# A change to a kernel

A Trainium2 kernel in raw Bass. Each change is traced through the code before it is run; then its result is given, and at the end why.

## The inputs

The reference program's inputs, by name, type and shape:

~~~text
x: float32 [3125, 256]
src: int32 [53125]
dst: int32 [53125]
edge_type_200: int32 [53125]
edge_weight: float32 [53125]
L0_gnn_Ws: float32 [4, 256, 64]
L0_gnn_bs: float32 [4, 64]
L0_gnn_aw: float32 [4, 129]
L0_gnn_ab: float32 [4]
L0_ffn_gate_w: float32 [256, 16]
L0_ffn_gate_b: float32 [16]
L0_ffn_w1: float32 [16, 256, 512]
L0_ffn_w2: float32 [16, 256, 512]
L0_ffn_w3: float32 [16, 512, 256]
L1_gnn_rel_emb: float32 [200, 256]
L1_gnn_weight_neighbor: float32 [256, 256]
L1_gnn_a: float32 [768, 1]
L1_gnn_W3: float32 [768, 768]
L1_gnn_loop_weight: float32 [256, 256]
L1_gnn_evolve_loop_weight: float32 [256, 256]
L1_ffn_attention_mask: float32 [8, 1, 1, 256]
L1_ffn_wr: float32 [256, 1]
L1_ffn_br: float32 [1]
L1_ffn_w1: float32 [256, 1024]
L1_ffn_b1: float32 [1024]
L1_ffn_w2: float32 [1024, 256]
L1_ffn_b2: float32 [256]
~~~

## The kernel

This version passes the check below. Parts that the changes do not touch are left out, as marked.

~~~python
# ... lines 1 to 6 stand in the diff
BF16 = mybir.dt.bfloat16
I32 = mybir.dt.int32
U32 = mybir.dt.uint32
I16 = mybir.dt.int16
ACT = mybir.ActivationFunctionType
AX = mybir.AxisListType
N, D, E, H, O = 3125, 256, 53125, 4, 64
NT = 200
P, NB = 125, 25
EC = E // P
EH = (E + 127) // 128 * 128
SL = 18
WIN = SL * 128
EP = E + WIN
NCH = NB * SL
# ... lines 22 to 25 left out
NX, HID = 16, 512
# ... lines 27 to 30 left out
FH = 1024
ST = (KSEL + 127) // 128
RH = 2 + 2 * D
RW = RH + D + 2
# ... lines 35 to 37 left out
class Lane:
    def __init__(self, sem):
        self.sem, self.count, self.ops, self.seen = sem, 0, [], {}
# ... lines 41 to 48 left out
    def sig(self, fn, *tickets):
        self.wait(*tickets)
        self.ops.append(lambda e: fn(e).then_inc(self.sem, 1))
        self.count += 1
        return self.sem, self.count
    def dma(self, slot, fn, *tickets):
        self.wait(*tickets)
        self.ops.append(lambda e: fn(e).then_inc(slot.sem, 16))
        slot.count += 16
        return slot.sem, slot.count
    @property
    def last(self):
        return self.sem, self.count
# ... lines 62 to 67 left out
    def guard(self, test, emit):
        at = self.count
        ops = self.collect(emit)
        self.ops.append(("if", test, ops, at, self.count - at))
    def run(self, e):
        def play(ops):
            for f in ops:
                if not isinstance(f, tuple):
                    f(e)
                elif f[0] == "if":
                    _, test, inner, at, signals = f
# ... lines 79 to 86 left out
                else:
                    _, turns, index, inner = f
# ... lines 89 to 102 left out
class Slot:
    def __init__(self, sem):
        self.sem, self.count = sem, 0
    @property
    def last(self):
        return self.sem, self.count
def gnn_ffn_kernel(nc, x, src, dst, etype, elem, Ws, bs, aw, ab, gate_w, gate_b, w1, w2, w3, rel, wn, a, W3,
                   loop_w, evolve_w, wr, br, fw1, fb1, fw2, fb2, out):
    ctx = ExitStack()
    with ctx:
        names = [0]
        def sb(scope, shape, dt, parts=None):
            names[0] += 1
            return scope.enter_context(nc.sbuf_tensor(f"t{names[0]}", list(shape), dt))
        def dram(name, shape, dt):
            return nc.dram_tensor(name, list(shape), dt).ap()
        def sem(name):
            return ctx.enter_context(nc.semaphore(name))
        PE, AC, DV, PO, SP = [Lane(sem(f"s_{n}")) for n in ("pe", "act", "dve", "pool", "sp")]
# ... lines 122 to 128 left out
        def weave(*gens):
            gens = list(gens)
            while gens:
                gens = [g for g in gens if next(g, gens) is not gens]
        def meet(*but):
            tickets = [q.last for q in lanes + [PX] + slots if q.count and q not in but]
            for q in lanes:
                q.wait(*tickets)
        class Slow:
            def __init__(self, name, start, turn):
# ... lines 139 to 143 left out
                first = Lane(sem(f"s_{name}_v")), Lane(sem(f"s_{name}_sp"))
                done = sem(f"s_{name}_done")
                ready = start(*first, own[0])
                def emit():
                    for q in self.qs:
                        q.ops.append(lambda e, q=q: (e.wait_ge(done, index[id(e)] + 1), e.sem_inc(q.spare, 1)))
                    turn(self.qs, own[1:], self.add, lambda e: index[id(e)])
                    self.qs[3].do(lambda e: e.sem_inc(done, 1), self.add.last)
                emit()
                for x in self.qs + own[1:] + [self.add]:
                    step[x.sem] = x.count
                for q, mine in zip(lanes, self.qs):
                    ops = [o for f, l in zip(first, (DV, SP)) if l is q for o in f.ops]
# ... lines 157 to 161 left out
        banks = [psum[:, i, :] for i in range(8)]
        def ts(q, out_, in_, s1, s2, op0, op1, *w, accum=None):
            kw = dict(accum_out=accum) if accum is not None else {}
            if op1 is None:
                return q.sig(lambda e: e.tensor_scalar(out_, in_, s1, None, op0, **kw), *w)
            return q.sig(lambda e: e.tensor_scalar(out_, in_, s1, s2, op0, op1, **kw), *w)
        def tt(q, out_, a_, b_, op, *w):
            return q.sig(lambda e: e.tensor_tensor(out_, a_, b_, op), *w)
        def stt(q, out_, a_, s, b_, op0, op1, *w, accum=None):
            kw = dict(accum_out=accum) if accum is not None else {}
            return q.sig(lambda e: e.scalar_tensor_tensor(out=out_, in0=a_, scalar=s, in1=b_, op0=op0, op1=op1, **kw), *w)
        def cp(q, out_, in_, *w):
            if q is AC:
                return q.sig(lambda e: e.activation(out_, in_, ACT.Copy), *w)
            return q.sig(lambda e: e.tensor_copy(out_, in_), *w)
        def act(out_, in_, func, *w, **kw):
            return AC.sig(lambda e: e.activation(out_, in_, func, **kw), *w)
# ... lines 179 to 184 left out
        def mm(out_, l, r, first, lastm, *w, sig=True, q=PE):
            fn = lambda e: e.matmul(out_, l, r, start=first, stop=lastm, skip_group_check=True)
            return q.sig(fn, *w) if sig else q.do(fn, *w)
# ... lines 188 to 199 left out
        class Ring:
            def __init__(self, tiles):
                self.tiles, self.used = tiles, []
            def dot(self, width, a_, s, b_, op0, op1, *w, accum):
                i, k = len(self.used), len(self.tiles)
                self.used.append(stt(DV, self.tiles[i % k][0:a_.shape[0], 0:width], a_, s, b_, op0, op1,
                                     *w, self.used[i - k] if i >= k else None, accum=accum))
                return self.used[-1]
        def floor_div(q, out_, in_, d, *w):
            t = ts(q, out_, in_, 0.5, 1.0 / d, ALU.add, ALU.mult, *w)
            t = ts(q, out_, out_, -0.5, MAGIC, ALU.add, ALU.add, t)
            return ts(q, out_, out_, MAGIC, None, ALU.subtract, None, t)
# ... lines 212 to 236 left out
        PO.sig(lambda e: e.affine_select(out=ident[:], in_=ident[:], compare_op=ALU.not_equal, fill=1.0, base=0,
                                         pattern=[[-1, 128]], channel_multiplier=1), t)
        PO.sig(lambda e: e.affine_select(out=tri_ge[:], in_=ones[:], compare_op=ALU.is_ge, fill=0.0, base=0,
                                         pattern=[[-1, 128]], channel_multiplier=1), t)
        PO.sig(lambda e: e.affine_select(out=tri_lt[:], in_=ones[:], compare_op=ALU.is_gt, fill=0.0, base=0,
                                         pattern=[[1, 128]], channel_multiplier=-1), t)
        PO.sig(lambda e: e.iota(iota_i[:], [[1, 128]], base=0, channel_multiplier=0))
        PO.sig(lambda e: e.iota(pidx_i[:], [[0, 1]], base=0, channel_multiplier=1))
        PO.sig(lambda e: e.iota(node_i[:], [[P, NB]], base=0, channel_multiplier=1))
        PO.sig(lambda e: e.iota(pat_i[:], [[P, NB]], base=0, channel_multiplier=0))
# ... lines 247 to 253 left out
        x_sb = sb(ctx, [P, NB, D], F32)
        src_c = sb(ctx, [128, NCH], F32)
        dst_c = sb(ctx, [128, NCH], F32)
        et_c = sb(ctx, [128, NCH], F32)
# ... lines 258 to 262 left out
        mv = sb(ctx, [P, NB, 2], F32)
        var = sb(ctx, [P, NB], F32)
        rstd = sb(ctx, [P, NB], F32)
        nscr = sb(ctx, [P, NB], F32)
        nbias = sb(ctx, [P, NB], F32)
        def rsqrt_steps(y, v, scr, *w):
# ... lines 269 to 272 left out
            for _ in range(3):
                t = tt(DV, scr, y, y, ALU.mult, t)
                yield t
                t = stt(DV, scr, scr, -0.5, v, ALU.mult, ALU.mult, t)
                yield t
                t = stt(DV, y, scr, 1.5, y, ALU.add, ALU.mult, t)
# ... lines 279 to 281 left out
        def stats(xs, mv, var, rstd, scr, bn, *w):
# ... lines 283 to 286 left out
            for i in range(k):
                DV.sig(lambda e, i=i: e.bn_aggr(mv[:, i, :], bn[:, i, :]), t)
            t = ts(DV, var, mv[:, :, 1], 1e-5, None, ALU.add, None, DV.last)
            return rsqrt(rstd, var, scr, t)
        wn_sb = sb(ctx, [128, 2, D], F32)
        rel_sb = sb(ctx, [100, 2, D], F32)
        fb1_sb = sb(ctx, [128, FH // 128], F32)
        fb2_b = sb(ctx, [128, D], F32)
        wr_b = sb(ctx, [128, D], F32)
        br_b = sb(ctx, [128, 1], F32)
        wsd = sb(ctx, [128, 3, D], F32)
        hrs = sb(ctx, [128, NCH], F32)
# ... lines 299 to 303 left out
        iota_h = sb(ctx, [128, 128], BF16)
# ... lines 305 to 308 left out
        el_c = sb(L0, [128, NCH], F32)
# ... lines 310 to 313 left out
        ce = sb(L0, [128, NCH, H], F32)
        hib = sb(L0, [128, NCH], F32)
        sdst = sb(L0, [128, NCH], F32)
# ... lines 317 to 340 left out
        def load_x(g):
            return load(SP, s_x[g], x_sb[:, 5 * g:5 * g + 5, :], x_v[:, 5 * g:5 * g + 5, :])
# ... lines 343 to 366 left out
        def scores_of_weights():
# ... lines 368 to 378 left out
            for h in range(H):
                for k in range(2):
                    mm(banks[4][:, 8 * k + 2 * h:8 * k + 2 * h + 2], wT[:, 2 * h + k, :], awT[:, 0:2, h], True, True, t, sig=False)
                t1 = mm(banks[4][0:1, 16 + 2 * h:18 + 2 * h], awT[:, 2, h:h + 1], awT[:, 0:2, h], True, True)
# ... lines 383 to 388 left out
            E_["bsa"] = mm(banks[6][:, 0:H], ones[0:1, :], bsa[:, 2, :], True, True, t)
# ... lines 390 to 404 left out
        sel = sb(L0a, [NB, NCH], F32)
# ... lines 406 to 412 left out
        vmask = sb(L0a, [128, NCH], F32)
# ... lines 414 to 421 left out
        PO.sig(lambda e: e.iota(b2304_i[:], [[0, 1]], base=0, channel_multiplier=WIN))
        PO.sig(lambda e: e.iota(woff_i[:], [[90 * 128, 5]], base=0, channel_multiplier=128))
        PO.sig(lambda e: e.iota(lim_i[:], [[P, NB]], base=P, channel_multiplier=0))
# ... lines 425 to 428 left out
        t = PO.sig(lambda e: e.affine_select(out=sel[:], in_=ones[0:NB, 0:1].broadcast_to([NB, NCH]),
                                             compare_op=ALU.is_ge, fill=0.0, base=0,
                                             pattern=[[1, NCH]], channel_multiplier=-SL), PO.last)
        t_wcon = PO.sig(lambda e: e.affine_select(out=sel[:], in_=sel[:], compare_op=ALU.is_ge, fill=0.0, base=SL - 1,
                                                  pattern=[[-1, NCH]], channel_multiplier=SL), t)
# ... lines 434 to 466 left out
        def edges():
            cp(DV, row16[:, 0, :], dst_i[:], t_dst)
            fill(DV, cnt[:], 0.0)
            used, first = [], DV.last
            for b in range(1, NB):
                used.append(ts(DV, junk[:, b % 4, :], row16[:, 0, :], float(P * b), 0.0, ALU.is_lt, ALU.add, first,
                               used[b - 5] if b >= 5 else None, accum=cnt[0:P, b:b + 1]))
# ... lines 474 to 486 left out
            t1 = mm(banks[7][0:NB, 0:1], cnt[0:P, 0:NB], ones[0:P, 0:1], True, True, t_cnt, t_const)
            t2 = mm(banks[7][:, 32:64], ones[0:P, :], cnt[0:P, :], True, True)
# ... lines 489 to 492 left out
            t = ts(DV, lo_t[:], lo_t[:], MAGIC, None, ALU.subtract, None, t)
            yield
            t3 = tt(DV, stc[:], banks[7][0:NB, 0:1], b2304[:], ALU.subtract, t1, t2, t_wcon)
            t6 = cp(DV, st_f[:], banks[7][:, 32:64], t2)
            for i in range(5):
                t4 = mm(banks[5][0:90, i:i + 1], sel[:, 90 * i:90 * i + 90], stc[:], True, True, t3, t_wcon)
# ... lines 499 to 507 left out
            t = stt(DV, row16[:, 2, :], lo_t[:], -float(P), rec[:, :, 0], ALU.mult, ALU.add, t, t_rc)
# ... lines 509 to 514 left out
            t8 = tt(DV, wide[0:1, 0:NB - 1], st_f[0:1, 1:NB], st_f[0:1, 0:NB - 1], ALU.subtract, t6)
# ... lines 516 to 523 left out
            t9 = stt(DV, more_i[:], more_f[:, 0, :], 0.0625, more_f[:, 1, :], ALU.mult, ALU.mult, t9)
# ... lines 525 to 530 left out
            t8 = mm(banks[7][:, 304:305], ones[0:1, :], wide[0:1, 27:28], True, True, t8, t3, t6)
# ... lines 532 to 542 left out
            while len(t_tr) < 10:
# ... lines 544 to 566 left out
            t = ts(DV, hib[:], hib[:], MAGIC, float(P), ALU.subtract, ALU.mult, t)
# ... lines 568 to 570 left out
            E_["sd"] = stt(DV, sdst[:], src_c[:], dump[:, 0:1], vmask[:], ALU.subtract, ALU.mult, t2, t_dump)
# ... lines 572 to 578 left out
        def norms(g, xn_g, *w):
# ... lines 580 to 599 left out
        def shift(b):
            t_xn.append(act(xn[:, b % 4, :], x_sb[:, b, :], ACT.Identity, t_nb[b // 5], t_tr[b - 4] if b >= 4 else None,
                            scale=rstd[:, b:b + 1], bias=nb0[:, b:b + 1]))
        def turn(b):
# ... lines 604 to 641 left out
        chain = edges()
        for _ in range(5):
# ... lines 644 to 729 left out
        S = sb(L0, [128, 8, FW], F32)
# ... lines 731 to 747 left out
        def near(b, k):
            p = b % 2
            w = slice(k * WIN // NEAR, (k + 1) * WIN // NEAR)
            T["near", b, k] = act(gap[:, k % 2, :], rows[:, p, 0, w], ACT.Abs, T["row", b, 0], t_nn, T.get("ohd'%d" % (k % 2)),
                                  bias=nnode[:, b:b + 1])
            T["ohd", b, k] = act(ohd[:, p, w], gap[:, k % 2, :], ACT.Relu, T["near", b, k], T.get(("G", SL * b - SL - 1)),
                                 bias=1.0, scale=-1.0)
# ... lines 755 to 767 left out
        def prep(q):
            b, j0, n = subs[q]
            p = b % 2
            def equal(j):
                c = j - b * SL
                T["eq", j] = stt(DV, eq[:, j % 20, :], rsrc[:, p, 128 * c:128 * c + 128], src_c[:, j:j + 1], tri_ge[:],
                                 ALU.is_equal, ALU.mult, T["row", b, 2], T.get(("S", j - 20)), t_const, tc, accum=ecnt[:, j:j + 1])
# ... lines 775 to 794 left out
        def table(q):
            b, j0, n = subs[q]
            for i in range(n):
                c = j0 + i - b * SL
                for k in range(3):
                    T["T", q] = mm(banks[7][:, 100 * i:100 * i + 100], ohl[:, b % 2, 128 * c:128 * c + 128],
                                   tab[:, k, :], k == 0, k == 2, T["ohl", b], t_tab, T.get(("tm", q - 1)),
                                   sig=(i == n - 1 and k == 2))
        def feats(j):
            b, c = j // SL, j % SL
            for k, f in enumerate((f_hi, f_lo)):
                T["G", j] = mm(banks[j % 4][:, 0:GW], ohd[:, b % 2, 128 * c:128 * c + 128], f[:, b, :], k == 0, k == 1,
                               T["ohd", b, (128 * c + 127) * NEAR // WIN], t_fl[-1], t_fh[-1], E_["ones"], T.get(("vals", j - 4)), sig=(k == 1))
        def score(j):
# ... lines 809 to 812 left out
            T["w", j] = T["w", j + 1] = act(zw[:, j // 2 % 3, 1], zw[:, j // 2 % 3, 0], ACT.Exp, T["z", j], T.get(("vals", j - 5)),
                                            scale=-0.05)
        def weigh(j):
            v = lambda ap: ap.rearrange("p (h o) -> p h o", h=H)
            T["vals", j] = stt(DV, v(vals[:, j % 3, :]), zw[:, j // 2 % 3, 1, j % 2, :].unsqueeze(2).broadcast_to([128, H, O + 1]), 1.0,
                               v(banks[j % 4][:, 0:FW]), ALU.min, ALU.mult, T["w", j], T["G", j], T.get(("S", j - 3)))
        def merge(j):
            T["S", j] = mm(banks[4 + j % 3][:, 0:FW], eq[:, j % 20, :], vals[:, j % 3, :], True, True, T["vals", j], T["eq", j],
                           T.get(("Sc", j - 3)))
        def add(j):
# ... lines 823 to 832 left out
            if j == NCH - 1:
                T["add", j] = landed(NB - 1, s_last0)
        load(SP, s_wl, fb2_b[:], fb2.rearrange("(o d) -> o d", o=1).broadcast_to([128, D]))
        load(SP, s_wl, wr_b[:], wr.rearrange("d o -> o d").broadcast_to([128, D]))
# ... lines 837 to 849 left out
        for j in range(NCH):
            q, i, n = chunk_sub[j]
            if j + 3 < NCH:
# ... lines 853 to 860 left out
            if j % 2 == 0 and j + 3 < NCH:
# ... lines 862 to 868 left out
        t_sums = [s.last for s in s_add] + [T["add", NCH - 1]]
        meet()
        L0.close()
        LB = ctx.enter_context(ExitStack())
        lw = sb(LB, [128, 2, 2 * D], F32)
# ... lines 874 to 900 left out
        oh = big(2, NX, NB)
# ... lines 902 to 927 left out
        t_rep, t_half, t_sum, t_nb1, t_xn, t_tr, t_xT, t_lm, t_lg, t_xl, t_oh = [[] for _ in range(11)]
        fill(PO, keep[:], 1.0)
        t_keep = fill(PO, keep[:, :, 0:1], 0.0, PO.last)
        PO.sig(lambda e: e.iota(dest_i[:], [[0, 2], [P, NB]], base=1, channel_multiplier=1))
        PO.sig(lambda e: e.iota(spare_i[:], [[0, MT]], base=N + 1, channel_multiplier=1))
# ... lines 933 to 945 left out
        def sum_up(g):
# ... lines 947 to 959 left out
            xg = x_sb[:, 5 * g:5 * g + 5, :].rearrange("p k (h o) -> p k h o", h=H)
            t_sum.append(tt(DV, xg, xg, h4[:, :, :, 0:O], ALU.add, t))
        def moments1(g, t_in, t_out):
            s5 = slice(5 * g, 5 * g + 5)
            for i in range(5):
                t = DV.sig(lambda e, i=i: e.bn_stats(bn[:, i, :], x_sb[:, 5 * g + i, :]), t_in[g],
                           t_out[g - 1] if g else None)
                yield
            for i in range(5):
                DV.sig(lambda e, i=i: e.bn_aggr(mv[:, 5 * g + i, :], bn[:, i, :]), t)
                yield
            t = ts(DV, var[:, s5], mv[:, s5, 1], 1e-5, None, ALU.add, None, DV.last)
            yield
            for t in rsqrt_steps(rstd[:, s5], var[:, s5], nscr[:, s5], t):
                yield
            t_out.append(stt(DV, nbias[:, s5], mv[:, s5, 0], -1.0, rstd[:, s5], ALU.mult, ALU.mult, t))
        def norm1(g):
            p = g % 2
            for b in range(5 * g, 5 * g + 7):
                if b < 5 * g + 5:
                    t_xn.append(act(xn1[:, p, b - 5 * g, :], x_sb[:, b, :], ACT.Identity, t_nb1[g], t_tr[5 * g - 6] if g >= 2 else None,
                                    t_xl[g - 2] if g >= 2 else None, scale=rstd[:, b:b + 1], bias=nbias[:, b:b + 1]))
# ... lines 982 to 985 left out
            load(SP, s_x1, d_x2[625 * g:625 * g + 625].rearrange("(k p) d -> p k d", p=P), x_sb[:, 5 * g:5 * g + 5, :], t_sum[g])
# ... lines 987 to 994 left out
        def gate(b):
            g, i = b // 5, b % 5
            for k in range(2):
                t = mm(banks[3 + g % 3][0:P, NX * i:NX * i + NX], xT1[:, b % 3, k, :], gw[:, k, :], k == 0, k == 1, t_xT[b], t_gw,
                       t_lg[g - 3] if g >= 3 else None, sig=(k == 1))
            t_lm.append(t)
        def choose(g):
            for _ in range(6):
# ... lines 1003 to 1012 left out
            t = tt(DV, lg, lg, be(mx[:, s5]), ALU.subtract, t)
# ... lines 1014 to 1033 left out
            for k in range(2):
                t = tt(DV, oh[:, k, :, s5], ie, ef[:, k, s5].unsqueeze(1).broadcast_to([P, NX, 5]), ALU.is_equal, t2)
# ... lines 1036 to 1039 left out
            t_oh.append(tt(DV, both[:, :, s5], oh[:, 0, :, s5], oh[:, 1, :, s5], ALU.add, t))
# ... lines 1041 to 1058 left out
        load(SP, s_lw, lw[:, :, 0:D], loop_w.rearrange("(k p) d -> p k d", p=128))
        t_lw = load(SP, s_lw, lw[:, :, D:2 * D], evolve_w.rearrange("(k p) d -> p k d", p=128))
# ... lines 1061 to 1063 left out
        t1 = mm(banks[0][0:P, 0:NX], tri_lt[0:P, 0:P], tot[:], True, True, t_tot, t_xT[-1])
        t2 = mm(banks[1][:, 0:NX], ones[0:P, :], tot[:], True, True, t_xT[-1])
# ... lines 1066 to 1069 left out
        t = tt(DV, tbeg[:], tend[:], ntile[:], ALU.subtract, t)
        t = stt(DV, off[:], tbeg[0:P, :], 128.0, banks[0][0:P, 0:NX], ALU.mult, ALU.add, t, t1)
        t = stt(DV, both[:], incl[:], -1.0, off[:].unsqueeze(2).broadcast_to([P, NX, NB]), ALU.add, ALU.add, t)
        for k in range(2):
            t1 = tt(DV, oh[:, k], oh[:, k], both[:], ALU.mult, t)
            red(DV, pos[:, k, :], oh[:, k].rearrange("p e b -> p b e"), ALU.add, t1)
        t = floor_div(DV, tl[:], pos[:], 128, DV.last)
        t_ln = stt(DV, ln[:], tl[:], -128.0, pos[:], ALU.mult, ALU.add, t)
        bt = lambda ap: ap.unsqueeze(2).broadcast_to([P, NB, MT])
        t_ot = []
        for k in range(2):
            t = tt(DV, ot[:, k, :, 1, :], iota[0:P, 0:MT].unsqueeze(1).broadcast_to([P, NB, MT]), bt(tl[:, k, :]),
                   ALU.is_equal, t_ln)
            t1 = tt(DV, ot[:, k, :, 0, :], ot[:, k, :, 1, :], bt(dest[:, k, :]), ALU.mult, t, t_dest)
            t_ot.append((t1, tt(PO, ot[:, k, :, 1, :], ot[:, k, :, 1, :], bt(gg[:, k, :]), ALU.mult, t, t1)))
        def tile_table():
            t = tt(DV, cmp_[:], tend[0:1, :].unsqueeze(1).broadcast_to([1, MT, NX]),
                   iota[0:1, 0:MT].unsqueeze(2).broadcast_to([1, MT, NX]), ALU.is_le, t_tend)
            t2 = stt(DV, puts[:], iota[0:1, 0:4], -1.0, tend[0:1, NX - 1:NX].broadcast_to([1, 4]), ALU.mult, ALU.add, t_tend)
# ... lines 1089 to 1094 left out
            for out_, in_, d, w in ((te[:, 1, :], te[:, 0, :], WR, t), (puts[:], puts[:], 4, t2)):
# ... lines 1096 to 1099 left out
                t3 = ts(DV, out_, out_, MAGIC, None, ALU.subtract, None, w)
                yield
            t1 = stt(DV, te[:, 1, :], te[:, 1, :], -float(WR), te[:, 0, :], ALU.mult, ALU.add, t3)
# ... lines 1103 to 1111 left out
        def lists():
            for i in range(2 * NB):
# ... lines 1114 to 1116 left out
                if i % 4 == 3:
                    t = act(og[:], iota[0:P, :], ACT.Abs, w, AC.last, scale=-1.0, bias=ln[:, k, b:b + 1])
                    t = act(o, og[:], ACT.Relu, t, scale=-1.0, bias=1.0)
                else:
                    t = ts(DV, o, iota[0:P, :], ln[:, k, b:b + 1], None, ALU.is_equal, None, w)
                t_l.append(mm(banks[2][:, 0:2 * MT], o, ot[:, k, b].rearrange("p s t -> p (s t)"), i == 0, i == 2 * NB - 1, t,
# ... lines 1123 to 1128 left out
        t1 = ts(DV, lt[:, 0, :], lst[:, 0, :], -1.0, 0.0, ALU.add, ALU.max, t)
        t_gidx = cp(DV, gidx[:], lt[:, 0, :], t1)
        t2 = stt(DV, lt[:, 1, :], lst[:, 0, :], 0.5, spare[:], ALU.is_lt, ALU.mult, t, t_dest)
        t2 = stt(DV, lt[:, 1, :], lst[:, 0, :], -1.0, lt[:, 1, :], ALU.add, ALU.add, t2)
# ... lines 1133 to 1139 left out
        fb1_r = sb(M3, [FH // 128, 128], F32)
# ... lines 1141 to 1207 left out
        def weigh_y(t):
            U["ye", t] = act(ye[:, t % 4, :], banks[6 + t % 2][:, 0:D], ACT.Copy, U["Y", t], U.get(("put", t - 4)),
                             scale=gwt[:, t:t + 1])
# ... lines 1211 to 1213 left out
        def weights_1():
# ... lines 1215 to 1217 left out
            PO.sig(lambda e: e.iota(iota2_i[:], [[1, NT]], base=0, channel_multiplier=0))
            L_["iota2"] = cp(PO, iota2[:], iota2_i[:], PO.last)
            cp(PO, iota2_h[:], iota2_i[:])
            L_["iota_h"] = cp(PO, iota_h[:], iota_i[:])
# ... lines 1222 to 1228 left out
            for k in range(6):
                t = stt(DV, junk1[:, k % 2, :], W3_sb[:, k, :], 1.0, a_b[:], ALU.mult, ALU.mult, t_w3,
                        U.get("junk1"), accum=wcol[:, k:k + 1])
# ... lines 1232 to 1235 left out
            for k0, k1 in ((0, 4), (4, 6)):
                for k in range(k0, k1):
                    t1 = mm(bank[:, 128 * (k - k0):128 * (k - k0) + 128], wcol[:, k:k + 1].broadcast_to([128, 128]), ident[:],
# ... lines 1239 to 1241 left out
            t = tr(bank[:, 0:FH // 128], fb1_r[:], ident[0:FH // 128, 0:FH // 128], t_w3, U["bank0"], q=PX)
            L_["fb1"] = evac(fb1_sb[:], bank[:, 0:FH // 128], t)
            yield
            for i in range(2):
                t = stt(DV, junk1[0:100, i, 0:D], rel_sb[:, i, :], 1.0, wsd[0:100, 2, :], ALU.mult, ALU.mult, L_["wsd"], t_wr,
                        U["junk%d" % (1 - i)], accum=hrc[:, i:i + 1])
# ... lines 1248 to 1253 left out
            for i in range(2):
                t1 = mm(bank[:, 100 * i:100 * i + 100], hrc[:, i:i + 1].broadcast_to([100, 128]), ident[0:100, 0:100],
# ... lines 1256 to 1258 left out
            for i in range(2):
                for k in range(2):
                    t1 = mm(bank[0:100, D * i:D * i + D], relT[:, k, i, :], wn_sb[:, k, :], k == 0, k == 1, t_relT, t_wr,
# ... lines 1262 to 1267 left out
        for t in range(-2, MT + 1):
# ... lines 1269 to 1289 left out
            if t >= 0 and next(beside, beside) is beside:
                u, n = t - DOT0, MT0 - DOT0
                for j in range(NCH * u // n, min(NCH, NCH * (u + 1) // n)) if u >= 0 else ():
                    ring6.dot(NT, iota2[:], et_c[:, j:j + 1], hr_b[:], ALU.is_equal, ALU.mult, L_["hrb"], L_["iota2"],
                              accum=hrs[:, j:j + 1])
# ... lines 1295 to 1313 left out
        L1 = ctx.enter_context(ExitStack())
        loops = sb(L1, [P, NB, 2 * D], F32)
        hd = sb(L1, [P, NB], F32)
        dstl = sb(L1, [128, NCH], F32)
        L1a = ctx.enter_context(ExitStack())
        h2 = sb(L1a, [P, 2, 5, D], F32)
        rest = sb(L1a, [P, 2, 5, D], F32)
        row2 = sb(L1a, [P, 2, 5, RW // 2], F32)
        row2_h = row2[:].bitcast(BF16)
# ... lines 1323 to 1325 left out
        t_nb2, t_hn, t_hi, t_rest, t_sc, t_hst, t_ht, t_hT, t_lp, t_lo = [[] for _ in range(10)]
        t_x2 = [load(SP, s_x2[g], x_sb[:, 5 * g:5 * g + 5, :], d_x2[625 * g:625 * g + 625].rearrange("(k p) d -> p k d", p=P), t_put)
                for g in range(5)]
        t_one = fill(PO, row2_h[:, :, :, RW - 2:RW], 1.0)
        wsd_c = wcol[:, 0:4].rearrange("p (s k) -> p k s", k=2)
        t = tt(DV, dstl[:].rearrange("p (b c) -> p b c", c=SL), dst_c[:].rearrange("p (b c) -> p b c", c=SL),
               pat[:].unsqueeze(2).broadcast_to([128, NB, SL]), ALU.subtract)
        t_dstl = stt(DV, dstl[:], slow[:, 0:1].broadcast_to([128, NCH]), 65536.0, dstl[:], ALU.mult, ALU.add, t)
        def norm2(g):
            p = g % 2
            for b in range(5 * g, 5 * g + 7):
# ... lines 1337 to 1342 stand in the diff
                    loop_product(b - 2)
        def turn2(b):
            for k in range(2):
                t = tr(banks[b % 3][:, k * P:k * P + P], h2[:, (b // 5) % 2, b % 5, 128 * k:128 * k + 128], ident[0:P, 0:P],
                       t_hn[b], t_hT[b - 3] if b >= 3 else None, sig=(k == 1))
            t_ht.append(t)
            t_hT.append(cp(AC, hT[:, b % 3].rearrange("p k n -> p (k n)"), banks[b % 3][:, 0:2 * P], t,
                           t_lp[b - 3] if b >= 3 else None))
        def loop_product(b):
            g, i = b // 5, b % 5
            for k in range(2):
                mm(banks[6 + g % 2][0:P, 2 * i:2 * i + 2], hT[:, b % 3, k, :], wsd_c[:, k, :], k == 0, k == 1, t_hT[b],
                   t_sc[g - 2] if g >= 2 else None, sig=False)
            for k in range(2):
                t = mm(banks[3 + b % 3][0:P, :], hT[:, b % 3, k, :], lw[:, k, :], k == 0, k == 1, t_lw,
                       t_lo[b - 3] if b >= 3 else None, sig=(k == 1))
            t_lp.append(t)
            t_lo.append(cp(AC, loops[:, b, :], banks[3 + b % 3][0:P, :], t))
# ... lines 1361 to 1368 stand in the diff
            t = cp(DV, mid, rest[:, p], t, t_hst[g - 2] if g >= 2 else None)
            yield
            t = tt(DV, lo, rest[:, p], mid, ALU.subtract, t)
            yield
            sc2 = banks[6 + g % 2][0:P, 0:10].rearrange("p (b s) -> p b s", s=2)
# ... lines 1374 to 1380 stand in the diff
                norm2(g)
                weave(rows2(g))
        t_rows = [s.last for s in s_h]
        meet()
        L1a.close()
        wt = sb(L1, [P, NB], F32)
# ... lines 1387 to 1409 left out
        def turn1_(qs, own, add, index):
# ... lines 1411 to 1416 left out
            for h_, r_, w in ((h_src, r_src, t1), (h_dst, r_dst, t2)):
                lo, mid, hi = [r_[:].bitcast(BF16)[:, 2 + D * i:2 + D * i + D] for i in range(3)]
                t = tt(dv, h_[:], lo, mid, ALU.add, w)
                t = tt(dv, h_[:], h_[:], hi, ALU.add, t)
            stt(dv, jk1[:, 0, :], h_dst[:], 1.0, wsd[:, 1, :], ALU.mult, ALU.mult, t, accum=s1[:, 0:1])
            t = stt(dv, jk1[:, 1, :], r_row[:], 1.0, wsd[:, 2, :], ALU.mult, ALU.mult, t3, accum=s1[:, 1:2])
            t = tt(dv, s1[:, 0:1], s1[:, 0:1], s1[:, 1:2], ALU.add, t)
            t = tt(dv, s1[:, 0:1], s1[:, 0:1], r_src[:, 0:1], ALU.add, t, t1)
            t = stt(dv, s1[:, 0:1], s1[:, 0:1], 0.01, s1[:, 0:1], ALU.mult, ALU.max, t)
            t = ac.sig(lambda e: e.activation(s1[:, 1:2], s1[:, 0:1], ACT.Exp), t)
            t = dv.sig(lambda e: e.reciprocal(s1[:, 2:3], s1[:, 1:2]), t)
            t = tt(dv, val1[:, D:D + 1], s1[:, 1:2], s1[:, 2:3], ALU.mult, t)
            t1 = tt(dv, r_row[:], r_row[:], h_src[:], ALU.add, t, t3)
            t = ts(dv, val1[:, 0:D], r_row[:], val1[:, D:D + 1], None, ALU.mult, None, t, t1)
            put_sums(pe, ac, po, add, d_agg, same1, val1, sum1, ri1, t, t_eq, t_ri)
        Slow("b", start1, turn1_)
# ... lines 1433 to 1441 stand in the diff
        load(SP, s_wf, fw1_sb[:], fw1.rearrange("(k p) h -> p k h", p=128))
# ... lines 1443 to 1449 stand in the diff
        junk3 = sb(L1, [128, 4, P], BF16)
        ring3 = Ring([junk3[:, i, :] for i in range(4)])
        agg = sb(L1, [P, 2, SW], F32)
# ... lines 1453 to 1461 stand in the diff
        key_i = sb(L1, [P, 2, NB], I32)
        key1 = sb(L1, [P, 2, NB], F32)
        half = sb(L1, [P, NB], F32)
        bound = sb(L1, [128, 2, 1], F32)
        cand = sb(L1, [128, 31], F32)
        more1 = agg[:].rearrange("p i f -> p (i f)")[:, 0:32 * NB // 2].bitcast(BF16)[:, 0:31 * NB].rearrange("p (n b) -> p n b", b=NB)
        cnt1 = sb(L1, [P, 31], F32)
        passed = sb(L1, [128, 31], F32)
        digit = sb(L1, [128, 1], F32)
        flags = sb(L1, [P, 2, NB], F32)
        upto = sb(L1, [P, 2, NB], F32)
        taken = sb(L1, [P, NB], F32)
        s_msg = [slot(f"s_msg{i}") for i in range(RB)]
        s_out = slot("s_out")
        a_slow = sb(L1, [P, D + 1], F32)
        s_slow = sem("s_slow")
        s_last1 = Slot(sem("s_last1"))
        V = {}
# ... lines 1480 to 1482 left out
        SS, EX, AL, NA = range(4)
        def fetch_row(j):
            fn = lambda e: e.indirect_dma_start(msg[:, j % RB, 0:RW // 2], None, d_h,
                                                bass.IndirectOffsetOnAxis(ap=src_r[:, j:j + 1], axis=0))
            w = t_srci, t_gap, V.get(("sum", j - RB)), *t_rows
            if j % SL == SL - 1:
                more(j // SL, s_last1, fn, *w)
            else:
                V["row", j] = PO.dma(s_msg[j % RB], fn, *w)
            if j % SL == 2 and j > SL:
                V["row", j - 3] = landed(j // SL - 1, s_last1)
            if j == NCH - 1:
                V["row", j] = landed(NB - 1, s_last1)
        def hd_row(b):
            assert 3 not in held
            V["hdp", b] = mm(banks[3][:, 256:256 + P], hd[:, b:b + 1].broadcast_to([P, 128]), ident[0:P, 0:P],
# ... lines 1499 to 1501 left out
        def look(j):
            b = j // SL
            V["et", j] = ts(DV, msg_h[:, j % RB, RW:RW + NT], iota2_h[:], et_c[:, j:j + 1], None, ALU.is_equal, None,
                            V.get(("sum", j - RB)))
            V["look", j] = ring3.dot(P, iota[:, 0:P], dstl[:, j:j + 1], hd_b[:, b % 2, :], ALU.is_equal, ALU.mult, V["hdb", b],
                                     t_dstl, accum=hds[:, j:j + 1])
        def alphas(q):
            j0 = q * SUB
            js = slice(j0, j0 + SUB)
            v = lambda i: sc[:, q % NS, i, :]
            t = tt(DV, v(SS), hds[:, js], hrs[:, js], ALU.add, V["look", j0 + SUB - 1], V.get(("oh", j0 - (NS - 1) * SUB - 1)))
            yield
            s0 = j0 % RB
            t = tt(DV, v(SS), v(SS), msg[:, s0:s0 + SUB, 0], ALU.add, t,
                   *[V["row", j] for j in range(j0, j0 + SUB)])
            yield
            t = stt(DV, v(SS), v(SS), 0.01, v(SS), ALU.mult, ALU.max, t)
            V["ex", q] = act(v(EX), v(SS), ACT.Exp, t)
        def weights_of(q):
            v = lambda i: sc[:, q % NS, i, :]
            t = rcp(v(SS), v(EX), V["ex", q])
            yield
            t = tt(DV, v(AL), v(EX), v(SS), ALU.mult, t)
# ... lines 1525 to 1533 stand in the diff
                V["sum", j] = mm(banks[b % 2][0:P, 0:width], ohe[:, j % 12, 0:P], msg_h[:, j % RB, first:first + width],
                                 c == 0 and first == RH, c == SL - 1 and first == 2,
                                 V["oh", j], V["row", j], V["et", j], V.get(("agg", b - 2)), sig=(first == 2))
        def from_slow(b):
            p = b % 2
            def get(b=b):
                SP.ops.append(lambda e: e.wait_ge(*V["agg", b]))
                SP.ops.append(lambda e: e.dma_start(a_slow[:], d_agg[P * b:P * b + P]).then_inc(s_slow, 16))
            def take(b=b):
                DV.ops.append(lambda e: e.wait_ge(s_slow, 16 * b + 16))
                DV.ops.append(lambda e: e.tensor_tensor(agg[:, p, 0:D], agg[:, p, 0:D], a_slow[:, 0:D], ALU.add))
# ... lines 1545 to 1548 left out
        def finish(b):
# ... lines 1550 to 1552 left out
            V["agg", b] = act(agg[:, p, :], banks[p][0:P, 0:SW], ACT.Copy, V["sum", b * SL + SL - 1], V.get(("vT", b - 2)),
                              V.get(("deg", b - 2)), scale=-1.0)
# ... lines 1555 to 1569 left out
            cp(AC, aggT[:, p].rearrange("p k n -> p (k n)"), banks[2][:, 0:2 * P], t, V.get(("mm", b - 2)))
# ... lines 1571 to 1578 left out
            for k in range(2):
                mm(banks[3][0:P, 0:D], aggT[:, p, k, :], wn_sb[:, k, :], k == 0, False, V["aggT", b], V.get("bank3"), sig=False)
            for k in range(2):
                t1 = mm(banks[3][0:P, 0:D], vT[:, p, k, :], relwn[:, k, :], False, k == 1, sig=(k == 1))
            V["mm", b] = t1
            xb = x_sb[:, b, :]
            t = stt(DV, xb, loops[:, b, 0:D], deg[:, p, 0:1], xb, ALU.mult, ALU.add, t)
            yield
            t = stt(DV, xb, loops[:, b, D:2 * D], deg[:, p, 1:2], xb, ALU.mult, ALU.add, t)
# ... lines 1588 to 1590 left out
            V["bank3"] = V["x3", b] = stt(DV, xb, banks[3][0:P, 0:D], 0.0, xb, ALU.max, ALU.add, t, V["mm", b])
            yield
        def norm3(i, b0, b1):
            p, n = i % 2, b1 - b0
            s = slice(b0, b1)
            t = V["x3", b1 - 1]
            for b in range(b0, b1):
                t1 = DV.sig(lambda e, b=b: e.bn_stats(bn[:, b - b0, :], x_sb[:, b, :]), t, V.get(("mv", i - 1)))
                yield
            for b in range(b0, b1):
                V["mv", i] = DV.sig(lambda e, b=b: e.bn_aggr(mv[:, b, :], bn[:, b - b0, :]), t1)
            t = ts(DV, var[:, s], mv[:, s, 1], 1e-5, None, ALU.add, None, V["mv", i])
# ... lines 1603 to 1621 stand in the diff
            p, n = i % 2, b1 - b0
            w = P * n
            for b in range(b0, b1):
                k0 = b - b0
                while 2 in held:
                    yield
                for k in range(2):
                    t = tr(banks[2][:, P * k:P * k + P], xn3[:, p, k0, 128 * k:128 * k + 128], ident[0:P, 0:P], V["xn3", b],
                           V.get("bank2"), sig=(k == 1))
                if b == b1 - 1:
                    V["turn", i] = t
                V["bank2"] = t = cp(AC, xT3[:, :, P * k0:P * k0 + P], banks[2][:, 0:2 * P].rearrange("p (k n) -> p k n", k=2), t,
                                    V.get(("up", i - 1)))
                yield
            m0 = 0
            per = 4 // n
            while m0 < FH // 128:
                ms = range(m0, min(m0 + 4 * per, FH // 128))
                for m in ms:
                    bank = 4 + (m - m0) // per
                    o = banks[bank][:, w * ((m - m0) % per):w * ((m - m0) % per) + w]
# ... lines 1643 to 1650 stand in the diff
                    bank = 4 + (m - m0) // per
                    o = banks[bank][:, w * ((m - m0) % per):w * ((m - m0) % per) + w]
                    t2 = act(gf[:, m, 0:w], o, ACT.Gelu_apprx_tanh, t1, V.get(("down", i - 1)), bias=fb1_sb[:, m:m + 1])
                for bank in range(4, 8):
                    V["bank%d" % bank] = t2
                yield
                m0 = ms[-1] + 1
            yield
            for b in range(b0, b1):
                k0 = b - b0
                bank = 4 + k0
                for m in range(FH // 128):
                    t = mm(banks[bank][0:P, 0:D], gf[:, m, P * k0:P * k0 + P], fw2_sb[:, m, :], m == 0, m == FH // 128 - 1,
                           t2, V.get("bank%d" % bank), sig=(m == FH // 128 - 1))
                    if m % 2:
# ... lines 1666 to 1672 stand in the diff
        for j in range(RB):
            fetch_row(j)
        hd_row(0)
# ... lines 1676 to 1688 stand in the diff
                while ("sum", b * SL + SL - 1) not in V:
                    yield
                yield from finish(b)
                if b + 1 == GROUPS[i][1]:
                    norms.append(norm3(i, *GROUPS[i]))
                    i += 1
        norms, pending, tails = [], [], [steps()]
        def advance(*kinds):
            for gens in kinds:
# ... lines 1698 to 1709 stand in the diff
                if j + (LEAD + 1) * SUB < NCH:
                    look(j + (LEAD + 1) * SUB)
# ... lines 1712 to 1724 stand in the diff
            t1 = ts(DV, key_i[:, 0, :], bits, 1, 16, ALU.logical_shift_left, ALU.logical_shift_right, t)
            t1 = ts(DV, key_i[:, 1, :], bits, 0x7fff, None, ALU.bitwise_and, None, t)
            t2 = ts(DV, half[:], wt[:], 0.0, 0.5, ALU.is_ge, ALU.subtract, t)
            t1 = cp(DV, key1[:], key_i[:], t1)
            t = stt(DV, key1[:], key1[:], 2.0, half[:].unsqueeze(1).broadcast_to([P, 2, NB]), ALU.mult, ALU.mult, t1, t2)
            for i, steps_ in enumerate(((4096, 256, 16, 1), (4096, 256, 16, 1))):
                bnd = bound[:, i, :]
                t_b = fill(DV, bnd, -65536.0 if i == 0 else -32768.0)
                if i:
                    t = ts(DV, key1[:, 0, :], key1[:, 0, :], bound[0:P, 0, :], 131072.0, ALU.subtract, ALU.mult, t)
                    t = tt(DV, key1[:, 1, :], key1[:, 1, :], key1[:, 0, :], ALU.add, t)
                t_key = t
                for k, step in enumerate(steps_):
# ... lines 1738 to 1742 left out
                    t = mm(banks[0][:, 0:n], ones[0:P, :], cnt1[:, 0:n], True, True, t)
                    yield
                    yield
                    t = ts(DV, passed[:, 0:n], banks[0][:, 0:n], KSEL - 0.5, 0.0, ALU.is_gt, ALU.add, t, accum=digit[:])
                    t_b = t = stt(DV, bnd, digit[:], float(step), bnd, ALU.mult, ALU.add, t)
            ts(DV, flags[:, 0, :], key1[:, 1, :], bound[0:P, 1, :], None, ALU.is_gt, None, t)
            t_fl = ts(DV, flags[:, 1, :], key1[:, 1, :], bound[0:P, 1, :], None, ALU.is_equal, None)
            fl = lambda ap: ap.rearrange("p i b -> p (i b)")
            t1 = mm(banks[0][0:P, 0:2 * NB], ones[0:P, 0:P], fl(flags[:]), True, True, t_fl)
            t2 = mm(banks[1][0:P, 0:2 * NB], tri_lt[0:P, 0:P], fl(flags[:]), True, True)
# ... lines 1753 to 1756 left out
            t = tt(DV, up_, up_, banks[0][0:P, NB:2 * NB], ALU.subtract, t)
            t = tt(DV, up_, up_, banks[1][0:P, NB:2 * NB], ALU.add, t, t2)
            t = stt(DV, taken[:], up_, KSEL - 0.5, flags[:, 1, :], ALU.is_lt, ALU.mult, t)
            t = tt(DV, taken[:], taken[:], flags[:, 0, :], ALU.add, t)
            V["taken"] = tt(DV, taken[:], taken[:], wt[:], ALU.mult, t)
        weave(select(), (None for layer in pending for _ in layer))
        for g in (0, 1, 2, 3, 4):
            for b in range(5 * g, 5 * g + 5):
# ... lines 1765 to 1773 stand in the diff
        block.sync(SP.run)
        block.gpsimd(PO.run)
        block.vector(DV.run)
        block.scalar(AC.run)
        block.tensor(PE.run)
_INS = ["x", "src", "dst", "edge_type_200", "edge_weight", "L0_gnn_Ws", "L0_gnn_bs", "L0_gnn_aw", "L0_gnn_ab",
        "L0_ffn_gate_w", "L0_ffn_gate_b", "L0_ffn_w1", "L0_ffn_w2", "L0_ffn_w3", "L1_gnn_rel_emb",
# ... lines 1781 to 1783 left out
def kernel(**inputs):
    import numpy as _np
    import concourse.bacc as _bacc
    from concourse import mybir as _mybir
    from concourse.bass_utils import run_bass_kernel_spmd as _run
# ... lines 1789 to 1801 left out
~~~

## The check

Each version is built for the chip and then run in the instruction-level simulator with its race detector on. The run must end, and the outputs must be finite and agree with the reference within bounds. A version can fail by a data race, a semaphore race, a deadlock, NaN or inf, wrong values, a read of memory that it has not written, or a refusal by the build. The simulator fills memory that was never written with NaN and refuses most reads of bytes that still belong to an earlier tile. The race detector takes semaphore waits and drains, with what follows from them, as order. Queue order serves between TensorE's matmuls and transposes, except in the row-tile case below; on another engine it does not order a compute instruction's write after an earlier compute instruction's read, whatever the distance. It also counts as data races, when nothing orders them, two engines on one PSUM bank and 32-partition quadrant, reads included; two matmuls from different row tiles of one tiling mode into one bank and quadrant; and two Pool instructions in which different Q7 cores both read or both write the same 16 partitions, the cores being counted from each operand's start partition. A wait on an engine's compute instruction covers its earlier compute instructions. Most reads of SBUF or PSUM bytes last written under another tensor's name are refused, padding included.

## Change 1, to the kernel above

~~~diff
--- before.py
+++ after.py
@@ -1,6 +1,7 @@
 import concourse.bass as bass
 from concourse import mybir
 from concourse.alu_op_type import AluOpType as ALU
+import itertools
 from contextlib import ExitStack
 F32 = mybir.dt.float32
 F32R = mybir.dt.float32r
@@ -1337,6 +1338,8 @@
                 if b < 5 * g + 5:
                     t_hn.append(act(h2[:, p, b - 5 * g, :], x_sb[:, b, :], ACT.Identity, t_nb2[g], t_ht[5 * g - 6] if g >= 2 else None,
                                     t_rest[g - 2] if g >= 2 else None, scale=rstd[:, b:b + 1], bias=nbias[:, b:b + 1]))
+                    t_hi.append(act(row2_h[:, p, b - 5 * g, RH:RH + D], x_sb[:, b, :], ACT.Identity, t_hst[g - 2] if g >= 2 else None,
+                                    scale=rstd[:, b:b + 1], bias=nbias[:, b:b + 1]))
                 if 5 * g < b < 5 * g + 6:
                     turn2(b - 1)
                 if b >= 5 * g + 2:
@@ -1361,8 +1364,7 @@
         def rows2(g):
             p = g % 2
             lo, mid, hi = [row2_h[:, p, :, 2 + D * i:2 + D * i + D] for i in range(3)]
-            t_hi.append(cp(PO, hi, h2[:, p], t_hn[5 * g + 4], t_hst[g - 2] if g >= 2 else None))
-            t = tt(PO, rest[:, p], h2[:, p], hi, ALU.subtract, t_hi[g])
+            t = tt(PO, rest[:, p], h2[:, p], hi, ALU.subtract, t_hi[5 * g + 4])
             t_rest.append(t)
             yield
             yield
@@ -1374,7 +1376,7 @@
             cp(DV, row2[:, p, :, 0:1], sc2[:, :, 0:1], t_lp[5 * g + 4], t_hst[g - 2] if g >= 2 else None)
             t_sc.append(cp(DV, hd[:, 5 * g:5 * g + 5], sc2[:, :, 1]))
             t_hst.append(load(SP, s_h[p], d_h[625 * g:625 * g + 625].rearrange("(k p) d -> p k d", p=P), row2[:, p], t_sc[g], t,
-                              t_hi[g], t_one))
+                              t_hi[5 * g + 4], t_one))
         for g in range(-1, 5):
             weave(*([moments1(g + 1, t_x2, t_nb2)] if g + 1 < 5 else []))
             if g >= 0:
@@ -1433,9 +1435,9 @@
         LS.close()
         SUB = 3
         NSUB = NCH // SUB
-        LEAD = 4
+        LEAD = 5
         NS = LEAD + 3
-        RB = 7 * SUB
+        RB = 8 * SUB
         fw1_sb = sb(L1, [128, 2, FH], F32)
         fw2_sb = sb(L1, [128, FH // 128, D], F32)
         s_wf = slot("s_wf")
@@ -1443,7 +1445,7 @@
         t_wf = load(SP, s_wf, fw2_sb[:], fw2.rearrange("(k p) d -> p k d", p=128))
         msg = sb(L1, [128, RB, (RW + NT) // 2], F32)
         msg_h = msg[:].bitcast(BF16)
-        ohe = sb(L1, [128, 12, 128], BF16)
+        ohe = sb(L1, [128, 14, 128], BF16)
         hd_b = sb(L1, [128, 2, P], F32)
         hds = sb(L1, [128, NCH], F32)
         sc = sb(L1, [128, NS, 4, SUB], F32)
@@ -1453,9 +1455,9 @@
         aggT = sb(L1, [128, 2, 2, P], F32)
         vT = sb(L1, [100, 2, 2, P], F32)
         deg = sb(L1, [P, 2, 2], F32)
-        xn3 = sb(L1, [P, 2, 4, D], F32)
-        xT3 = lw[:].rearrange("p k d -> p (k d)")[:, 0:8 * P].rearrange("p (k n) -> p k n", k=2)
-        gf = sb(L1, [128, FH // 128, 4 * P], F32)
+        xn3 = sb(L1, [P, 2, 2, D], F32)
+        xT3 = lw[:].rearrange("p k d -> p (k d)")[:, 0:4 * P].rearrange("p (k n) -> p k n", k=2)
+        gf = sb(L1, [128, FH // 128, 2 * P], F32)
         junk4 = sb(L1, [P, 2, D], BF16)
         ring4 = Ring([junk4[:, i, :] for i in range(2)])
         src_r = sb(L1, [128, NCH], I32)
@@ -1525,9 +1527,10 @@
             yield
             V["al", q] = stt(DV, v(NA), v(AL), -2.0, v(AL), ALU.add, ALU.mult, t)
         def dst_row(j):
+            V["one", j] = ts(DV, ohe[:, j % 14, :], iota_h[:], dstl[:, j:j + 1], None, ALU.is_equal, None, V.get(("sum", j - 14)), t_dstl)
+        def weigh_row(j):
             q, i = j // SUB, j % SUB
-            V["oh", j] = ts(DV, ohe[:, j % 12, 0:P], iota_h[:, 0:P], dstl[:, j:j + 1], sc[:, q % NS, NA, i:i + 1], ALU.is_equal,
-                            ALU.mult, V["al", q], V.get(("sum", j - 12)), t_dstl)
+            V["oh", j] = act(ohe[:, j % 14, :], ohe[:, j % 14, :], ACT.Copy, V["one", j], V["al", q], scale=sc[:, q % NS, NA, i:i + 1])
         def sum_rows(j):
             b, c = j // SL, j % SL
             for first, width in ((RH, SW), (2 + D, D), (2, D)):
@@ -1603,19 +1606,21 @@
             yield
             for t in rsqrt_steps(rstd[:, s], var[:, s], nscr[:, s], t):
                 yield
-            t = stt(DV, nbias[:, s], mv[:, s, 0], -1.0, rstd[:, s], ALU.mult, ALU.mult, t)
+            t1 = stt(DV, nbias[:, s], mv[:, s, 0], -1.0, rstd[:, s], ALU.mult, ALU.mult, t)
+            t = ts(DV, nscr[:, s], rstd[:, s], 1.0, None, ALU.add, None, t)
+            yield
             while i >= 2 and ("turn", i - 2) not in V:
                 yield
             for b in range(b0, b1):
-                V["xn3", b] = act(xn3[:, p, b - b0, :], x_sb[:, b, :], ACT.Identity, t, V.get(("turn", i - 2)), V.get(("base", i - 2)),
+                V["xn3", b] = act(xn3[:, p, b - b0, :], x_sb[:, b, :], ACT.Identity, t1, V.get(("turn", i - 2)), V.get(("dot", i - 2)),
                                   scale=rstd[:, b:b + 1], bias=nbias[:, b:b + 1])
+                V["base", b] = act(loops[:, b, D:2 * D], x_sb[:, b, :], ACT.Identity, t, V["x3", b], scale=nscr[:, b:b + 1],
+                                   bias=nbias[:, b:b + 1])
                 yield
             pending.append(last_layer(i, b0, b1))
             for b in range(b0, b1):
                 f = xn3[:, p, b - b0, :]
-                t = ring4.dot(D, f, 1.0, wr_b[0:P, :], ALU.mult, ALU.mult, V["xn3", b], accum=wt[:, b:b + 1])
-                yield
-                V["base", i] = tt(DV, loops[:, b, D:2 * D], x_sb[:, b, :], f, ALU.add, V["xn3", b], V["x3", b])
+                V["dot", i] = t = ring4.dot(D, f, 1.0, wr_b[0:P, :], ALU.mult, ALU.mult, V["xn3", b], accum=wt[:, b:b + 1])
                 yield
             V["wt", i] = tt(DV, wt[:, s], wt[:, s], br_b[0:P, 0:1].broadcast_to([P, n]), ALU.add, t)
         def last_layer(i, b0, b1):
@@ -1643,8 +1648,8 @@
                     for k in range(2):
                         t1 = mm(o, fw1_sb[:, k, 128 * m:128 * m + 128], xT3[:, k, 0:w], k == 0, k == 1, t, t_wf,
                                 V.get("bank%d" % bank), sig=(k == 1))
-                        if n > 1 or (k == 1 and m % 2):
-                            yield
+                    if n > 1 or m % 2:
+                        yield
                 V["up", i] = t1
                 yield
                 for m in ms:
@@ -1666,7 +1671,7 @@
                         yield
                 V["down", i] = t
                 V["bank%d" % bank] = V["y", b] = tt(DV, loops[:, b, 0:D], banks[bank][0:P, 0:D], fb2_b[0:P, :], ALU.add, t, V["x3", b])
-        GROUPS = [(0, 4), (4, 8), (8, 12), (12, 16), (16, 20), (20, 22), (22, 23), (23, 24), (24, 25)]
+        GROUPS = [(b, b + 2) for b in range(0, 22, 2)] + [(22, 23), (23, 24), (24, 25)]
         slow_test = lambda e: slow_in[id(e)] > 0
         for q in (SP, DV):
             q.do(lambda e: slow_in.__setitem__(id(e), e.value_load(st_i[0:1, 26:27], min_val=0, max_val=E)))
@@ -1676,13 +1681,13 @@
         for j in range(LEAD * SUB + SUB):
             look(j)
         for q in range(LEAD):
-            for _ in alphas(q):
-                pass
-            if q < 2:
-                for _ in weights_of(q):
+            for f in (alphas(q), *([weights_of(q)] if q < 3 else [])):
+                for _ in f:
                     pass
-        for j in range(SUB):
+        for j in range(3 * SUB):
             dst_row(j)
+        for j in range(2 * SUB):
+            weigh_row(j)
         def steps():
             i = 0
             for b in range(NB):
@@ -1698,12 +1703,12 @@
                 if gens and next(gens[0], gens) is gens:
                     gens.pop(0)
         for q in range(NSUB):
-            chain = [f for f in ((alphas(q + LEAD) if q + LEAD < NSUB else None), (weights_of(q + 2) if q + 2 < NSUB else None)) if f]
+            chain = [f for f in ((alphas(q + LEAD) if q + LEAD < NSUB else None), (weights_of(q + 3) if q + 3 < NSUB else None)) if f]
             if q % 6 == 0 and q // 6 + 1 < NB:
                 hd_row(q // 6 + 1)
             for j in range(q * SUB, q * SUB + SUB):
-                if j + SUB < NCH:
-                    dst_row(j + SUB)
+                if j + 2 * SUB < NCH:
+                    weigh_row(j + 2 * SUB)
                 sum_rows(j)
                 if j + RB < NCH:
                     fetch_row(j + RB)
@@ -1712,13 +1717,18 @@
                 for f in chain:
                     next(f, None)
                 advance(tails, norms)
-                if j % 9 % 2 == 0:
+                if j + 3 * SUB < NCH:
+                    dst_row(j + 3 * SUB)
+                advance(norms)
+                if j % 5 % 2 == 0:
                     advance(pending)
             for f in chain:
                 for _ in f:
                     pass
-        while tails or norms:
-            advance(tails, norms, pending)
+        for i in itertools.count():
+            if not tails and not norms:
+                break
+            advance(tails, norms, *([pending] if i % 4 == 0 else []))
         def select():
             t = V["wt", len(GROUPS) - 1]
             bits = wt[:].bitcast(I32)
@@ -1765,9 +1775,9 @@
                 y, base = loops[:, b, 0:D], loops[:, b, D:2 * D]
                 if g % 2:
                     t = act(y, y, ACT.Copy, V["taken"], V["y", b], scale=taken[:, b:b + 1])
-                    t = tt(PO, x_sb[:, b, :], y, base, ALU.add, t)
+                    t = tt(PO, x_sb[:, b, :], y, base, ALU.add, t, V["base", b])
                 else:
-                    t = stt(DV, x_sb[:, b, :], y, taken[:, b:b + 1], base, ALU.mult, ALU.add, V["taken"], V["y", b])
+                    t = stt(DV, x_sb[:, b, :], y, taken[:, b:b + 1], base, ALU.mult, ALU.add, V["taken"], V["y", b], V["base", b])
             load(SP, s_out, out[625 * g:625 * g + 625].rearrange("(k p) f -> p k f", p=P), x_sb[:, 5 * g:5 * g + 5, :], t)
         meet()
         block = ctx.enter_context(nc.Block())
~~~

### Trace

1. Hunks in order:
   - `import itertools`.
   - norm2: an ACT write of the `hi` part of `row2_h`, appended to `t_hi` per block.
   - rows2: the PO copy to `hi` is gone. The PO subtract and the store wait `t_hi[5g+4]`.
   - LEAD 4 to 5 (NS 7 to 8), RB 21 to 24 (`msg`, `s_msg`), ohe 12 to 14 slots.
   - xn3 to 2 blocks per half, xT3 to 4P columns, gf to 2P.
   - dst_row is split: DV writes the one-hot, ACT `weigh_row` scales it in place.
   - norm3: `nscr = rstd + 1`, and `base` moves from DV to ACT with key ("base", b). The ring key is now ("dot", i).
   - last_layer yields once per m. GROUPS are 11 pairs and 3 singles.
   - Prologue depths, main loop order, advance rates and tail loop change. The final adds wait `V["base", b]`.

2. The `hi` write. Columns are RH=514 to 770 and rows2's `hi` is 2+512=514 to 770, the same bytes; `t_one` fills 770:772, which is disjoint. Does ACT overwrite bytes that the g-2 store still reads? The act waits `t_hst[g-2]`, and rows2(g-2) appended that before norm2(g). It names no `t_nb2[g]`, but the h2 act just before it on the ACT queue waits it, and rstd and nbias are written before that ticket. Closed.

3. The removed PO copy carried waits on `t_hn[5g+4]` and `t_hst[g-2]`. The subtract reads h2, written by ACT before `t_hi[5g+4]`; waiting a later ACT instruction covers the earlier ones. It writes rest[p], which DV read at g-2 for mid and lo. The chain is lo tt(g-2), then store g-2, then the ACT wait on `t_hst[g-2]`, then `t_hi[5g+4]`, then PO. For g=4, `t_hi[24]` is the last of 25 entries. The value is the same affine result rounded to bf16, with the remainder computed against it.

4. Space. One msg row is (772+200)/2*4 = 1944 bytes, so three more add 5832. ohe adds 512, sc adds 48. gf loses 8*250*4 = 8000 and xn3 loses 4096. The net is 5704 bytes less. Three more semaphores come through `s_msg`; the Trainium skill gives 256 per core and the total in use cannot be formed, since slot creation is partly left out. A growth of three is small.

5. msg ring with RB=24. fetch_row(j+24) at trip j waits sum(j), just emitted. look(j+18) waits sum(j-6), present. s0 = j0 % 24 is a multiple of 3, at most 21, so `s0:s0+3` stays inside. look(18) at trip 0 needs `V["hdb", 1]`; hd_row(1) runs at q=0 before the j loop. At trip 18, look(36) uses hdb 2 from hd_row(2) at q=6. Prologue looks 0..17 touch block 0 only.

6. Can two transfers on `s_last1` be confused, with the wider ring issuing row 35 earlier? Row 35 is fetched at trip 11 and waits sum(11). Row 17 is waited by alphas(5), whose steps fall at trips 0, 1 and 2, with the row wait in the second, at trip 1. dst_row(11) is emitted on DV at trip 2, after that wait. Then one(11), weigh_row(11), sum(11) and the fetch of 35 follow. In general row r is waited at trip r-16, and dst_row(r-6) comes at trip r-15. The margin is one trip but it holds. For r=431: wait at 415, dst_row(425) at 416, fetch 449 after sum(425). PE's later wait on row r needs increments already ordered before it by the same chain. The key for row 17 is set by prologue fetch 20. The bodies of `more` and `landed` are left out.

7. sc ring. alphas(q+5) has j0=3q+15 and waits oh(3q+15-22)=oh(3q-7). Slot (q+5)%8 was last used by q-3, rows 3q-9..3q-7, so the last reader is named; it is now an ACT ticket and covers the earlier ACT reads. The first real case is q'=8: oh(2). The NA write by weights_of comes later on DV behind that wait. weights_of(q+3) needs ex(q+3): the prologue gives ex 0..4, and the loop made ex(q+3) at q-2.

8. ohe. Prologue: one 0..8, oh 0..5, al 0..2. Trip 0: weigh_row(6) needs one(6) and al(2), both present; sum_rows(0) uses oh(0); dst_row(9) writes slot 9. Trip 3: weigh_row(9) needs al(3), finished at the end of q=0. Trip 5: dst_row(14) takes slot 0 and waits sum(0). Middle trip 200: dst_row(209) waits sum(195), issued. Last: weigh_row(449) at 443, dst_row(449) at 440. Does DV overwrite before ACT has read? sum(j-14) waits oh(j-14), so both the PE and ACT accesses are behind it. The full 128-column write is from iota_h and the act covers the same columns, so no unwritten column is scaled. ACT Copy with a `[P,1]` scale is an affine with a pointer operand, which the Trainium skill (ScalarE: Activation LUTs) allows. 1.0 or 0.0 times NA rounded to bf16 matches the former product.

9. norm3. nscr is rsqrt's scratch; `t` from rsqrt_steps is its last ticket, so the new write follows the last scratch read. `base` = x*(rstd+1)+nbias = x+xn, the former sum up to rounding. ACT waits `t` for nscr, and DV's earlier nbias write is covered. It overwrites `loops[:, b, D:2*D]`, last read by DV inside finish(b) before x3(b), which is waited. xn3 half p is overwritten only after turn(i-2) (PE) and dot(i-2) (DV); norms run one at a time, so that dot key is final. The `while` forces turn to exist.

10. last_layer with n=2: w=250, per=2, so m 0..7 sit in banks 4..7, 500 of 512 columns, in one pass. The second m's start clears bits in a bank whose first group is already complete, which by the Trainium skill on PSUM clears bits, not data. Gelu waits t1, the last up matmul; down writes bank 4+k0 after t2, the last gelu. The next group's bank 4 and 5 wait y, 6 and 7 wait t2. gf waits down(i-1), xT3 waits up(i-1). gf index P*k0+P is at most 250, and xT3 is 250 wide. Single groups have w=125, per=4, banks 4 and 5, as before.

11. GROUPS: range(0,22,2) gives 11 pairs up to 22, then 22, 23, 24, 14 in all; steps() indexes 13 last, at b=24. Could a generator spin at build? A norm waiting on turn(i-2) needs pending to move; the tail loop moves it whenever i%4==0, starting at 0. tails still move once per trip, so finish's bank 3 hold against `assert 3 not in held` keeps its timing. Leftover layers drain through the weave one after another, so every y exists before the final adds.

12. Final adds. PO and DV now write x_sb[b], which ACT reads for base and xn; both wait `V["base", b]`, and the xn act precedes it on ACT. PO's DV predecessors are covered through the act that waits `taken`. Every new ticket is emitted before its waiter, so no cycle arises from order.

13. Nothing found fails. The riskiest accesses are the in-place ACT scaling of ohe, closed by `V["one", j], V["al", q]` with `V.get(("sum", j - 14))`, and the one-trip margin on `s_last1`, closed by dst_row(j+9) following alphas' row wait. What remains open is the left-out bodies of `more`, `landed` and finish. The forecast is that the version passes.

Verdict before the run: it passes the check (chance of passing: 83 in 100).

### Result

The version failed with a data race.

~~~text
RaceCondition: Single-core race (core 0)
READ(t209) without proper synchronization with prior op WRITE(t209) which is Activation instruction #1792, but this READ is only synchronized with Activation instructions through #1790.
Prior Instruction I-22490 : ACT Activation wait:S[s_dve]>=2863 out=[dt.bfloat16@t209_set:[[1792, 128], [1, 128]]] in=[dt.bfloat16@t209_set:[[1792, 128], [1, 128]], 0, dt.float32@t212_set+59:[[96, 128], [1, 1]], 0] func=ActivationFunctionType.Copy  update:S[s_act]++1
Current Instruction I-34654 :  PE Matmult wait:S[s_dve]>=2789 out=[dt.float32@psum_set:[[4096, 125], [1, 458]]] in=[dt.bfloat16@t208_set+12178:[[23328, 128], [1, 458]], dt.bfloat16@t209_set:[[1792, 128], [1, 125]]] start_tensor_calc=False stop_tensor_calc=False tile_size=(128, 128) tile_position=(0, 0) 
~~~

## Trying a fix

Tensor `t209` with rows of 1792 = 14*128 elements is `ohe`; its 14 slots come from the change. The Activation write is at offset 0, slot 0, and its scale `t212+59` is `sc` slot 4, NA, i=2, so q=4 and j=14. The PE read takes `msg` at 12178 = 12*972+514, which is row 12, first matmul, yet it also reads `ohe` slot 0. `sum_rows`, which the change left alone, still indexes `ohe[:, j % 12, 0:P]`, while the enlarged ring is written with `j % 14`. Row 12 thus waits `V["oh", 12]`, Activation #1790, but reads the slot of row 14, written by #1792. Step 8 of the trace missed this. The line of the change that set it off is the new modulus in `dst_row` and `weigh_row`. The reader must use the same modulus; returning the writers to 12 would undo the deeper ring. No other printed `ohe` access uses 12.

~~~diff
--- before.py
+++ after.py
@@ -1535,5 +1535,5 @@
             b, c = j // SL, j % SL
             for first, width in ((RH, SW), (2 + D, D), (2, D)):
-                V["sum", j] = mm(banks[b % 2][0:P, 0:width], ohe[:, j % 12, 0:P], msg_h[:, j % RB, first:first + width],
+                V["sum", j] = mm(banks[b % 2][0:P, 0:width], ohe[:, j % 14, 0:P], msg_h[:, j % RB, first:first + width],
                                  c == 0 and first == RH, c == SL - 1 and first == 2,
                                  V["oh", j], V["row", j], V["et", j], V.get(("agg", b - 2)), sig=(first == 2))
~~~

Row j is now written, scaled and read in one slot, so the wait on `V["oh", j]` covers the bytes that PE reads, and `V.get(("sum", j - 14))` names the true last reader. The patch adds no count and no bytes. The run stopped at row 12, so a second fault in later trips could have been hidden: the reuse of `s_last1`, the new norm and layer timing, or left-out lines. The printed waits for these hold, so passing is likely. Chance of passing: 85 in 100.

The patched version passed the check.

The run confirms the cause and the patch: with the reader on `j % 14` the whole check passes, so no second fault that the check can find was hidden behind row 12. The patched version was not run on a chip. The patch cures the fault, because each row is now read from the slot it was written to; it adds no wait and gives up neither overlap nor any part of the change. The printed lines show no other place to mend.

## Why change 1 failed

A wait covers only the instructions up to its ticket; this rule comes from the message and the code. Before the change `dst_row` and `sum_rows` shared `j % 12`, and `V.get(("sum", j - 12))` named the last reader of the slot being written, so each ticket belonged to the slot read.

A chip would be harmed. The engines are unsynchronised, and even with order added, slot 0 never holds row 12, so the sums would use another row's weights (values not run).

The trace in hindsight. Step 8 went wrong. It says "sum_rows(0) uses oh(0)" and "both the PE and ACT accesses are behind it", following tickets without ever quoting the matmul's operand. It assumed the PE read used the same modulus as the writers. The kernel listing prints the old index in `sum_rows`, on the line just past the end of the hunk that changes `weigh_row`; one trip at j = 12 gives 0 against 12. With that index `sum(j-14)` is no guard for the slot being overwritten: `dst_row(14)` overwrites slot 0 behind `sum(0)` alone, while the matmuls of row 12 have yet to read it. The matmuls never read slots 12 and 13. Its claim that the product matches the former one is true of what `weigh_row` writes, but the matmul takes its operand from that slot only where j % 12 equals j % 14, first in rows 0 to 11.

Step 1 also listed "ohe 12 to 14 slots" without listing its users. Its "last_layer yields once per m" holds for the pairs only: under `if n > 1 or m % 2` a single block yields after every second m. That slip plays no part in the failure. Step 13 named the in-place scaling of `ohe` as riskiest but closed it with tickets, the reader's `sum` ticket among them, and without the reader's index, so its "Nothing found fails" was wrong. The patched version differs from the failing one in that index alone.

To carry over. When a ring's slot count changes, find every subscript of that buffer, in unchanged lines outside the diff too, and compare the modulus of each reader and writer at the first index past the old size. A ticket keyed by row proves nothing about which slot is read.
